# A change to a kernel

A Trainium2 kernel in raw Bass. Each change is traced through the code before it is run; then its result is given, and at the end why.

## The inputs

From the reference program:

~~~python
kernel_name = 'mk_flamingo_gated_d1_seqx_r4_0a0707'
~~~

The reference program's inputs, by name, type and shape:

~~~text
x: float32 [4, 1024, 256]
ctx_768: float32 [4, 154, 192]
mask_BxS2_bk0: bool [4, 154]
g_xattn: float32 [1]
g_ffn: float32 [1]
L0_xattn_W_q: float32 [256, 512]
L0_xattn_W_k: float32 [192, 512]
L0_xattn_W_v: float32 [192, 512]
L0_xattn_W_o: float32 [512, 256]
L0_xattn_b_o: float32 [256]
L0_ffn_gate_w: float32 [32, 256]
L0_ffn_e_bias: float32 [32]
L0_ffn_up_w: float32 [32, 128, 256]
L0_ffn_down_w: float32 [32, 256, 128]
L0_ffn_shared_up_w: float32 [512, 256]
L0_ffn_shared_down_w: float32 [256, 512]
~~~

## The kernel

This version passes the check below. Parts that the changes do not touch are left out, as marked.

~~~python
from contextlib import ExitStack
import concourse.bass as bass
from concourse import mybir
F32 = mybir.dt.float32
BF16 = mybir.dt.bfloat16
I32 = mybir.dt.int32
U32 = mybir.dt.uint32
U8 = mybir.dt.uint8
ALU = mybir.AluOpType
ACT = mybir.ActivationFunctionType
AX_X = mybir.AxisListType.X
P = 128
EPS = 1e-5
BIG = 3.0e38
RSQRT_MAGIC = 1597463007.0
ROUTED_SCALE = 2.5
N_TOK, D = 4096, 256
NB, J = 4, 154
NH, DH, INNER = 8, 64, 512
KC, MC = D // P, INNER // P
NE, NG, GE, TOPG, TOPK = 32, 8, 4, 4, 6
NT = N_TOK // P
TB = 4
NBLK = NT // TB
JP = 160
NCH = NH * JP // P
N_WIN = 8
BANK_H = (3, 2, 3)
BANK_0 = (0, 3, 5)
HALVES = ((0, 4), (1, 5), (2, 6), (3, 7))
REGION = N_TOK + P
N_TILES = 224
N_PAIRS = N_TILES // 2
DUMMY = NE * REGION
WIN = P + J + P
V_SIZE = N_WIN * P
V_AT = NT * D
K_AT = V_AT + NB * V_SIZE
PROB_AT = K_AT + MC * NB * J
Q_AT = PROB_AT + NCH * P
ATT_AT = Q_AT + MC * P
TAIL = NE * 512
RING_BANKS = (0, 1, 2, 3, 4, 5, 7)
FIRST_Q = 11
HEAD_ORDER = ((0, 0), (1, 1), (0, 1), (1, 2), (2, 2), (3, 3), (2, 3), (3, 4), (4, 5), (5, 6), (4, 6), (5, 7), (6, 7),
              (7, 8), (6, 8), (7, 9))
# ... lines 47 to 53 stand in the diff
ROW_0 = DUMMY - TOPK * N_TOK
EARLY, EARLY_PAIRS, XT_EARLY = 8, 8, 6
SEG_END = (EARLY, EARLY, 12, 16, 20, 24, 28, 30, 31, NT)
NSEG = len(SEG_END)
NTAB = -(-NSEG // 4)
C_ALL = C_UP + 4 * NTAB
TABLES = [(4 * a, min(4, NSEG - 4 * a) * NE) for a in range(NTAB)]
DONE = [-(-((TOPK * P * t + NE * (P - 1)) // P) // 2) for t in SEG_END[:-1]]
assert (TOPK * P * EARLY - NE * (P - 1)) // P >= 2 * EARLY_PAIRS
PART_READY = {0: DONE[1], 8: DONE[2], 12: DONE[3], 16: DONE[4], 20: DONE[5], 24: DONE[6]}
PART_LOAD = {DONE[1] + 5 + 12 * t // 5: t for t in range(24)}
PART_LOAD.update({DONE[6] + 5 + 2 * i: 24 + i for i in range(4)})
STORED = sum(p + 13 < N_PAIRS for p in PART_LOAD)
N_EARLY, N_LAST = len(PART_LOAD), NT - SEG_END[6]
ROWS_T, UP, DOWN = 1, 3, 5
LATE = [(i, s) for i in range(FULL, NBLK) for s in range(8) if i >= GAP or s >= 4][:-TB]
SHARED_STEP = {1 + 27 * k // 7: task for k, task in enumerate(LATE)}
def flamingo_block(nc, x, ctx_t, mask, g_xattn, g_ffn, w_q, w_k, w_v, w_o, b_o, gate_t, e_bias,
                   w_sh, w_moe, consts, out):
    x_tiles = x.rearrange("(t p) d -> p t d", p=P)
    out_tiles = out.rearrange("(t p) d -> t p d", p=P)
    rows = nc.dram_tensor("routed_rows", [DUMMY + NE * P + P, ROW], F32, kind="Internal").ap()
    parts = nc.dram_tensor("token_parts", [TOPK * N_TOK + N_TILES * P, D], F32, kind="Internal").ap()
    part_tiles = parts[0:TOPK * N_TOK, :].rearrange("(t p k) d -> t p (k d)", p=P, k=TOPK)
    with ExitStack() as ctx:
        def sb(name, shape, dt):
            return ctx.enter_context(nc.sbuf_tensor(name, shape, dt))
# ... lines 81 to 83 left out
        x_all = sb("x_all", [P, NT, D], F32)
        big = sb("big", [P, TAIL + 4 * TB * P + TB * ROW + 432], F32)
        x_in = big[:, 0:V_AT].rearrange("p (t d) -> p t d", t=NT)
        v_all = [big[:, V_AT + b * V_SIZE:V_AT + (b + 1) * V_SIZE] for b in range(NB)]
# ... lines 88 to 95 left out
        cst = sb("cst", [P, C_ALL], F32)
        ident = cst[:, C_EYE:C_EYE + P]
        iota_e = cst[:, C_IOTA:C_IOTA + NE]
        base_e = cst[:, C_BASE:C_BASE + NE]
        iota_t = cst[:, C_TILE:C_TILE + N_TILES]
        bias_e = sb("bias_e", [P, NE], F32)
        bias_o = sb("bias_o", [P, D], F32)
        gates = sb("gates", [P, 2], F32)
        tanh_g = sb("tanh_g", [P, 2], F32)
        tri_bf = sb("tri_bf", [P, P], BF16)
        ones_bf = sb("ones_bf", [P, P], BF16)
        pad_row = sb("pad_row", [P, ROW], F32)
        st1 = sb("st1", [P, 4, 6], F32)
        mv1 = sb("mv1", [P, NT, 2], F32)
        rstd1 = sb("rstd1", [P, NT], F32)
        nwt = sb("nwt", [P, 3, NT], F32)
        st2 = sb("st2", [P, 6], F32)
        mask_bf = sb("mask_bf", [P, NB, J], BF16)
        mv2 = sb("mv2", [P, 2 * TB, 2], F32)
        rstd2 = sb("rstd2", [P, TB], F32)
        x_n1 = sb("x_n1", [P, 2, D], F32)
        x1t = sb("x1t", [P, KC, P], F32)
        x_n2 = sb("x_n2", [P, 8, ROW], F32)
        mid = sb("mid", [P, 12 * ROW + 2 * 1024], F32)
        ring = mid[:, 0:12 * ROW].rearrange("p (r j d) -> p r j d", r=6, j=2)
        hid = sb("hid", [P, 2, 4, TB * P], F32)
        h_late = hid[:, 1, :, :]
        h_odd = big[:, TAIL:TAIL + 4 * TB * P].rearrange("p (s n) -> p s n", s=4)
        h_shared = [h_late, h_odd] * 3 + [h_late, h_late]
        x_n2b = big[:, TAIL + 4 * TB * P:TAIL + 4 * TB * P + TB * ROW].rearrange("p (t d) -> p t d", t=TB)
        hid_0 = hid[:, 0, :, :].rearrange("p s n -> p (s n)")
        att = sb("att", [P, 3 * NCH * P], F32)
        prob = [att[:, 0:NCH * P], att[:, NCH * P:2 * NCH * P], big[:, PROB_AT:Q_AT]]
# ... lines 129 to 136 stand in the diff
        sums = big[:, 0:N_LAST * TOPK * D].rearrange("p (r k d) -> p r k d", r=N_LAST, k=TOPK)
        parts_sb = [a.rearrange("p (k d) -> p k d", k=TOPK) for a in (
            big[:, TAIL:TAIL + TOPK * D], big[:, TAIL + TOPK * D:TAIL + 2 * TOPK * D],
            x_n2[:, :, :].rearrange("p t d -> p (t d)")[:, 0:TOPK * D])]
        nmax = sb("nmax", [P, 2, NH], F32)
        esum = sb("esum", [P, 2, NH], F32)
        rsum = sb("rsum", [P, 2, NH], F32)
        exp_t = sb("exp_t", [P, P], F32)
        score = sb("score", [P, TB, NE], F32)
        biased = sb("biased", [P, TB, NE], F32)
        mx = sb("mx", [P, TB, 16], F32)
        mn = sb("mn", [P, TB, 16], F32)
        grp = sb("grp", [P, 4, TB, NG], F32)
        best = sb("best", [P, TB, 8], F32)
        group_2 = sb("group_2", [P, TB, 12], F32)
# ... lines 152 to 168 stand in the diff
        run_d = sb("run_d", [P, NE], F32)
        run_h = sb("run_h", [P, NE], F32)
# ... lines 171 to 189 stand in the diff
        skip = sb("skip", [P, NTAB], F32)
        row_i = sb("row_i", [1, N_TILES], I32)
        exp_i = sb("exp_i", [1, N_TILES], I32)
        end_i = sb("end_i", [1, NE], I32)
        flat = hid[:, :, :, :].rearrange("p a s n -> p (a s n)")
        wk, wv, wq, wo = [flat[:, i * 1024:(i + 1) * 1024].rearrange("p (c n) -> p c n", c=n)
                          for i, n in enumerate((2, 2, KC, MC))]
        ctx_w = mid[:, 0:2 * NB * WIN].rearrange("p (c b w) -> p c b w", c=2, b=NB)
        s_x = [sem(f"x_loaded_{i}") for i in range(4)]
        s_wk = sem("key_weights_loaded")
        s_wv = sem("value_weights_loaded")
        s_ctx = [sem(f"context_loaded_{i}") for i in range(2)]
        s_wq = sem("query_output_weights_loaded")
        s_const = sem("constants_loaded")
        s_mrow = sem("mask_row_loaded")
        s_sh = sem("shared_weights_loaded")
        s_we = [sem(f"expert_weights_loaded_{i}") for i in range(3)]
        s_clr = sem("buffers_cleared")
        s_ready = sem("constants_ready")
        s_tanh = sem("tanh_ready")
        s_mask = sem("mask_row_ready")
# ... lines 211 to 246 left out
        s_sel = sem("selection_ready")
        s_rk = sem("rank_psum")
        s_rkr = sem("rank_taken")
        s_slot = sem("slots_ready")
# ... lines 251 to 265 left out
        s_pick = sem("row_weights_ready")
# ... lines 267 to 274 left out
        def normed_blk(b):
            return norm_sets[b % 3 if b < NBLK - 1 else 3]
        def normed(t):
            return normed_blk(t // TB)[:, t % TB, :]
        def xt(p):
            return xt_early[p % 2] if p < XT_EARLY else xt_late[:, p % 2, :]
        block = ctx.enter_context(nc.Block())
        def map_groups():
            for b in range(0, NB, 2):
# ... lines 284 to 292 left out
        def _(sp):
# ... lines 294 to 301 left out
            sp.dma_start(rows[DUMMY:DUMMY + NE * P, :].rearrange("(t p) d -> p t d", p=P),
                         pad_row[:].unsqueeze(1).broadcast_to([P, NE, ROW])).then_inc(s_zf, 16)
# ... lines 304 to 310 left out
            regs = [[sp.alloc_register(f"sp_row_{i}_{j}") for j in range(4)] for i in range(4)]
            for q in range(NE // 4):
                sp.load(regs[q % 4], end_i[0:1, 4 * q:4 * q + 4])
                for j in range(4):
                    at = sp.snap(regs[q % 4][j], min_val=0, max_val=DUMMY)
                    sp.dma_start(rows[bass.ds(at, P), :], pad_row[:]).then_inc(s_zf, 16)
# ... lines 317 to 320 left out
            def load_rows(p):
                if p % 2 == 0:
                    sp.load(regs[p // 2 % 4], row_i[0:1, 2 * p:2 * p + 4])
                if p >= 6:
                    sp.wait_ge(s_step, ROWS_T + p - 6)
                    sp.wait_ge(s_pick, (p - 6) // 2 + 1)
                for j in range(2):
                    at = sp.snap(regs[p // 2 % 4][p % 2 * 2 + j], min_val=0, max_val=DUMMY + NE * P)
                    sp.dma_start(ring[:, p % 6, j, :], rows[bass.ds(at, P), :]).then_inc(s_ld[p % 6], 16)
# ... lines 330 to 352 left out
        def _(pool):
            for c in range(2):
                nc.gpsimd.memset(ctx_w[:, c, :, 0:P], 0.0)
                nc.gpsimd.memset(ctx_w[:, c, :, P + J:WIN], 0.0)
            for r in range(3):
                nc.gpsimd.memset(prob[r].rearrange("p (h j) -> p h j", h=NH)[:, :, J:JP], 0.0)
            nc.gpsimd.memset(pad_row[:], 0.0)
            for r in range(3):
                nc.gpsimd.memset(norm_sets[r][:, :, R_BASE:ROW], 0.0)
# ... lines 362 to 373 left out
            def normalise(T):
                pool.wait_ge(s_rs, T + 1)
                p3 = prob[T % 3].rearrange("p (h j) -> p h j", h=NH)[:, :, 0:J]
                nc.gpsimd.tensor_tensor(p3, p3, rsum[:, T % 2, :].unsqueeze(2).broadcast_to([P, NH, J]),
                                        ALU.mult).then_inc(s_pn, 1)
# ... lines 379 to 386 left out
            def scatter(i):
                t, k = i // TOPK, i % TOPK
                if t % TB == 0 and k == 0:
                    pool.wait_ge(s_slot, t // TB + 1)
                nc.gpsimd.indirect_dma_start(
                    rows, bass.IndirectOffsetOnAxis(ap=slots[:, t, k:k + 1], axis=0), normed(t), None
# ... lines 393 to 408 left out
            for p in range(N_PAIRS):
                pool.wait_ge(s_ey[p % 2], p // 2 + 1)
                pool.wait_ge(s_step, min(DOWN + p + 1, N_PAIRS + 4))
                for j in range(2):
                    nc.gpsimd.indirect_dma_start(
                        parts, bass.IndirectOffsetOnAxis(ap=place[:, p // 2 % 8, p % 2 * 2 + j:p % 2 * 2 + j + 1], axis=0),
                        y_sb[p % 8][:, j * D:(j + 1) * D], None,
                        bounds_check=bound, oob_is_err=False).then_inc(s_ys[p % 8], 16)
        @block.scalar
        def _(act):
            A = nc.scalar
            for b in range(0, NB, 2):
                for c in range(2):
                    act.dma_start(ctx_w[:, c, b:b + 2, P:P + J],
                                  ctx_t[:, c, b * J:(b + 2) * J].rearrange("p (b j) -> p b j", b=2)).then_inc(s_ctx[b // 2], 16)
            act.dma_start(gates[:, 0:1], g_xattn.partition_broadcast(P)).then_inc(s_const, 16)
            act.dma_start(gates[:, 1:2], g_ffn.partition_broadcast(P)).then_inc(s_const, 16)
            act.dma_start(cst[:], consts).then_inc(s_const, 16)
# ... lines 427 to 429 left out
            act.dma_start(mask_u8, mask.rearrange("b j -> (b j)").partition_broadcast(P)).then_inc(s_mrow, 16)
            act.wait_ge(s_const, 16 * 6)
            A.activation(tanh_g[:], gates[:], ACT.Tanh).then_inc(s_tanh, 1)
# ... lines 433 to 439 left out
            for g, (kind, b, n) in enumerate(groups):
# ... lines 441 to 448 left out
                if g == 8:
                    act.wait_ge(s_wq, 32)
                    A.activation(wo, wo, ACT.Copy, scale=tanh_g[:, 0:1]).then_inc(s_wos, 1)
                if kind == "k":
                    A.activation(k_all[:, n, 2 * b * J:2 * (b + 1) * J], ps[:, bank, 0:2 * J], ACT.Copy,
                                 scale=DH ** -0.5).then_inc(s_ma, 1)
                else:
                    A.activation(v_all[b][:, 512 * n:512 * n + 512], ps[:, bank, :], ACT.Copy).then_inc(s_ma, 1)
            def exps(T, q):
# ... lines 458 to 460 left out
                for i in range(BANK_H[q]):
                    h = BANK_0[q] + i
                    ins = A.activation(prob[T % 3][:, h * JP:h * JP + J], ps[:, q, i * J:(i + 1) * J], ACT.Exp,
                                       bias=nmax[:, T % 2, h:h + 1], accum_out=esum[:, T % 2, h:h + 1])
                ins.then_inc(s_exp, 1)
            def normalise(T):
                act.wait_ge(s_rs, T + 1)
                for h in range(NH):
                    p1 = prob[T % 3][:, h * JP:h * JP + J]
                    ins = A.activation(p1, p1, ACT.Copy, scale=rsum[:, T % 2, h:h + 1])
# ... lines 471 to 503 left out
            def logits_exp(b):
# ... lines 505 to 507 left out
                A.activation(exp_t[:], ps[:, 5, 0:P], ACT.Exp, scale=-1.0).then_inc(s_le, 1)
# ... lines 509 to 543 left out
                act.wait_ge(s_step, ROWS_T + p)
                if p == XT_EARLY:
                    act.wait_ge(s_sca[1], 16 * 24 * 3)
                A.activation(xt(p), ps[:, p % 2, :], ACT.Copy).then_inc(s_xts, 1)
            regs = [[act.alloc_register(f"act_exp_{i}_{j}") for j in range(4)] for i in range(2)]
            def copy_up(p):
                if p == 0:
                    act.wait_ge(s_row, 1)
                    for i in range(3):
                        act.wait_ge(s_we[i], 16)
                if p % 2 == 0:
                    act.load(regs[p // 2 % 2], exp_i[0:1, 2 * p:2 * p + 4])
                for j in range(2):
                    e = act.snap(regs[p // 2 % 2][p % 2 * 2 + j], min_val=0, max_val=NE - 1)
                    ins = A.activation(w_up[p % 2][:, j, :], w_exp[:, bass.ds(e, 1), 0:256].rearrange("p a n -> p (a n)"), ACT.Copy)
                ins.then_inc(s_ewu, 1)
            def save_out(p):
                act.wait_ge(s_step, DOWN + p)
                act.wait_ge(s_pick, p // 2 + 1)
                if p == 6:
                    act.wait_ge(s_sca[1], 16 * 24 * 2)
                if p >= 8:
# ... lines 566 to 572 stand in the diff
                    for i in range(8):
                        act.wait_ge(s_ys[i], 32 * -(-(PART_READY[t] - i) // 8))
                if t == 0:
                    act.wait_ge(s_dn2, 4)
                if t >= 3:
                    act.wait_ge(s_fin, t - 2)
                act.dma_start(parts_sb[t % 3].rearrange("p k d -> p (k d)"), part_tiles[t]).then_inc(s_pl[t % 3], 16)
            for p in range(2):
                save_rows_t(p)
                copy_up(p)
            for p in range(N_PAIRS + 2):
                if p + 2 < N_PAIRS:
                    save_rows_t(p + 2)
                    copy_up(p + 2)
                if p >= 2 and p % 2 == 0:
                    save_out(p - 2)
                if p in SHARED_STEP and SHARED_STEP[p][1] < 4:
                    hidden_late(*SHARED_STEP[p])
                if p in PART_LOAD:
                    load_parts(PART_LOAD[p])
            for t in range(NT - N_LAST, NT):
# ... lines 594 to 596 left out
        def _(dve):
            V = nc.vector
            def newton(var, y, a, half, tmp):
                V.tensor_scalar(a, var, EPS, None, ALU.add)
                V.tensor_scalar(half, var, EPS, -0.5, ALU.add, ALU.mult)
                dve.drain()
                V.tensor_scalar(tmp.bitcast(I32), a.bitcast(I32), 1, None, ALU.logical_shift_right)
                dve.drain()
                V.tensor_scalar(y.bitcast(I32), tmp.bitcast(I32), -1.0, RSQRT_MAGIC, ALU.mult, ALU.add)
                dve.drain()
                for _ in range(3):
                    V.tensor_tensor(a, y, y, ALU.mult)
                    dve.drain()
                    V.tensor_tensor(a, a, half, ALU.mult)
                    dve.drain()
                    V.scalar_tensor_tensor(y, a, 1.5, y, ALU.add, ALU.mult)
                    dve.drain()
# ... lines 614 to 616 left out
            V.tensor_scalar(mask_bf[:].rearrange("p b j -> p (b j)"), mask_u8, -1.0, BIG / DH, ALU.add, ALU.mult).then_inc(s_mask, 1)
            V.tensor_copy(tri_bf[:], cst[:, C_TRI:C_TRI + P])
            V.tensor_scalar(bias_o[:], bias_o[:], tanh_g[:, 0:1], None, ALU.mult)
            dve.wait_ge(s_clr, 1)
            V.memset(pad_row[:, R_BASE:R_BASE + 1], 1.0).then_inc(s_ready, 1)
# ... lines 622 to 628 left out
            def norm_in_scale(a, b):
                dve.drain()
                n = slice(a, b)
                newton(mv1[:, n, 1], rstd1[:, n], nwt[:, 0, n], nwt[:, 1, n], nwt[:, 2, n])
            def norm_in(T):
                if T >= 2:
                    dve.wait_ge(s_hx, T - 1)
                V.tensor_scalar(x_n1[:, T % 2, :], x_in[:, T, :], mv1[:, T, 0:1], rstd1[:, T:T + 1],
                                ALU.subtract, ALU.mult).then_inc(s_xn1, 1)
            for g, (kind, b, n) in enumerate(groups):
# ... lines 639 to 642 left out
                if kind == "k":
                    V.tensor_scalar(k_all[:, n, 2 * b * J:2 * (b + 1) * J], ps[:, bank, 0:2 * J], DH ** -0.5, None,
                                    ALU.mult).then_inc(s_mv, 1)
# ... lines 646 to 656 left out
                    norm_in_scale(4, 8)
            def maxima(T, q):
                if q == 0:
                    dve.wait_ge(s_sc, T + 1)
                h, n = BANK_0[q], BANK_H[q]
                V.tensor_reduce(nmax[:, T % 2, h:h + n], ps[:, q, 0:n * J].rearrange("p (a j) -> p a j", a=n),
                                op=ALU.max, axis=AX_X, negate=True).then_inc(s_max, 1)
            def invert(T):
                dve.wait_ge(s_exp, 3 * T + 3)
                V.reciprocal(rsum[:, T % 2, :], esum[:, T % 2, :]).then_inc(s_rs, 1)
            def normalise(T):
                p3 = prob[T % 3].rearrange("p (h j) -> p h j", h=NH)[:, :, 0:J]
                V.tensor_tensor(p3, p3, rsum[:, T % 2, :].unsqueeze(2).broadcast_to([P, NH, J]), ALU.mult).then_inc(s_pnv, 1)
            def residual(T):
                dve.wait_ge(s_av, T + 1)
                dve.wait_ge(s_xb, T + 1)
                V.tensor_tensor(x_all[:, T, :], ps[:, 7, 0:D], x_all[:, T, :], ALU.add).then_inc(s_x1, 1)
                dve.drain()
                V.bn_stats(st2[:], x_all[:, T, :])
                dve.drain()
                V.bn_aggr(mv2[:, T % (2 * TB), :], st2[:])
# ... lines 678 to 720 stand in the diff
                for i in range(TB):
                    T = TB * b + i
                    V.tensor_scalar(normed(T)[:, 0:D], x_all[:, T, :], mv[:, i, 0:1], rstd2[:, i:i + 1],
                                    ALU.subtract, ALU.mult).then_inc(s_xn2, 1)
            def add_shared(i, h):
                dve.wait_ge(s_dn, 2 * i + h + 1)
                x2 = x_all[:, TB * i + 2 * h:TB * i + 2 * h + 2, :].rearrange("p t d -> p (t d)")
                V.scalar_tensor_tensor(x2, ps[:, 6 + h, :], tanh_g[:, 1:2], x2, ALU.mult, ALU.add).then_inc(s_acc, 1)
            def add_late(t):
                dve.wait_ge(s_dn2, t - TB * FULL + 1)
                V.scalar_tensor_tensor(x_all[:, t, :], ps[:, 5, t % 2 * D:(t % 2 + 1) * D], tanh_g[:, 1:2], x_all[:, t, :],
                                       ALU.mult, ALU.add).then_inc(s_acc2, 1)
            first, other, low, chosen = [grp[:, i, :, :] for i in range(4)]
            def router_groups(b):
                dve.wait_ge(s_lt, b + 1)
                V.tensor_scalar(score[:].rearrange("p t e -> p (t e)"), ps[:, 5, 0:P], 1.0, None, ALU.add)
                dve.drain()
                V.reciprocal(score[:], score[:])
                dve.drain()
                V.tensor_tensor(biased[:], score[:], bias_e[:].unsqueeze(1).broadcast_to([P, TB, NE]), ALU.add)
                dve.drain()
# ... lines 742 to 752 left out
            def router_select(b):
                for i in range(TB):
                    V.max(best[:, i, :], group_2[:, i, :])
                dve.drain()
                V.memset(best[:, :, TOPG:8], -BIG)
                dve.drain()
                for i in range(TB):
                    V.match_replace(group_r[:, i, :], best[:, i, :], group_2[:, i, :], -2.0e38)
                dve.drain()
                V.tensor_tensor(chosen, group_r[:, :, 0:NG], group_2[:, :, 0:NG], ALU.not_equal)
                dve.drain()
                V.tensor_tensor(masked[:, :, 0:NE].rearrange("p t (g e) -> p t g e", g=NG),
                                biased[:].rearrange("p t (g e) -> p t g e", g=NG),
                                chosen.unsqueeze(3).broadcast_to([P, TB, NG, GE]), ALU.mult)
                dve.drain()
                V.tensor_scalar(masked[:, :, 0:NE], masked[:, :, 0:NE], 0.0, None, ALU.add)
                dve.drain()
                for i in range(TB):
                    V.max(best[:, i, :], masked[:, i, :])
                dve.drain()
                V.memset(best[:, :, TOPK:8], -BIG)
                dve.drain()
                for i in range(TB):
                    V.match_replace(masked_r[:, i, :], best[:, i, :], masked[:, i, :], -2.0e38)
# ... lines 777 to 782 stand in the diff
                V.tensor_reduce(run_d[:], sel[:].rearrange("p t e -> p e t"), op=ALU.add, axis=AX_X)
# ... lines 784 to 796 stand in the diff
                    V.tensor_tensor(run[:, seg * NE:(seg + 1) * NE], live, sel[:, 3, :], ALU.subtract)
                if TB * b + 2 in SEG_END:
                    seg = SEG_END.index(TB * b + 2) + 1
                    V.tensor_tensor(run[:, seg * NE:(seg + 1) * NE], live, run_h[:], ALU.subtract)
                if TB * (b + 1) in SEG_END[:-1]:
                    seg = SEG_END.index(TB * (b + 1)) + 1
# ... lines 803 to 830 stand in the diff
                        maxima(T, q)
                if T - 1 in DVE_NORM:
                    dve.drain()
                    normalise(T - 1)
                if T < 6:
                    stats(8 + 4 * T)
                    stats(10 + 4 * T)
                if T == 2:
                    norm_in_scale(8, 20)
                if T == 5:
                    norm_in_scale(20, NT)
                if T >= 3:
                    residual(T - 3)
                if T + 2 < NT:
                    norm_in(T + 2)
                if T % 4 == 1 and T >= 9:
                    router_slots((T - 9) // 4)
                if T == NT + 2:
                    V.memset(x_n2c[:, :, R_BASE:ROW], 0.0)
                if T % 4 == 2 and T >= 6:
                    norm_out((T - 6) // 4)
                if T % 4 == 3 and T >= 7:
                    router_groups((T - 7) // 4)
                if T % 4 == 0 and T >= 8:
                    router_select((T - 8) // 4)
                if T < NT:
                    invert(T)
            add_shared(0, 0)
            add_shared(0, 1)
            router_groups(7)
# ... lines 861 to 867 stand in the diff
            V.tensor_tensor(tiles_i, ps[:, 4, 0:4 * NTAB], cst[:, C_UP:C_UP + 4 * NTAB], ALU.add)
            dve.drain()
            V.tensor_scalar(tiles_i, tiles_i, 7, None, ALU.logical_shift_right)
            dve.drain()
            V.tensor_copy(tiles_c.rearrange("p s a n -> p (s a n)"), tiles_i)
            dve.drain()
            V.tensor_tensor(tiles_bf[:], tiles_c[:, 0, :, :], tiles_c[:, 1, :, :], ALU.subtract)
            V.tensor_tensor(tiles_f, tiles_c[:, 0, :, :], tiles_c[:, 1, :, :], ALU.subtract).then_inc(s_til, 1)
            V.tensor_scalar(spill, iota_t, float(P), cst[:, C_PAD:C_PAD + 1], ALU.mult, ALU.add)
            dve.drain()
            V.tensor_scalar(tile_key[:], spill, float(ROW_0 + 1 - TOPK * N_TOK), None, ALU.add)
            dve.wait_ge(s_cum, 1)
            V.tensor_copy(cum[:], ps[:, 4, 64:64 + 2 * NTAB:2])
            dve.drain()
            V.tensor_tensor(excl[:], cum[:], tiles_f[:, :, 0], ALU.subtract)
            V.tensor_tensor(skip[:], tiles_c[:, 0, :, 0], cum[:], ALU.subtract)
            dve.drain()
            for a, (_, n) in enumerate(TABLES):
                V.tensor_scalar(skip_m[0:n, a * P:(a + 1) * P], skip[0:n, a:a + 1].broadcast_to([n, P]), float(P),
                                cst[0:n, C_SEG:C_SEG + 1], ALU.mult, ALU.add)
                V.tensor_scalar(inside[0:n, a, 0:N_TILES], cst[0:n, C_TILE:C_TILE + N_TILES], excl[0:n, a:a + 1], None, ALU.is_ge)
            dve.drain()
            for a, (_, n) in enumerate(TABLES):
                V.scalar_tensor_tensor(inside[0:n, a, 0:N_TILES], cst[0:n, C_TILE:C_TILE + N_TILES], cum[0:n, a:a + 1],
                                       inside[0:n, a, 0:N_TILES], ALU.is_lt, ALU.mult).then_inc(s_pst, 1)
            dve.wait_ge(s_tab, 1)
            V.tensor_tensor(tile_key[:], tile_key[:], ps[:, 5, 0:N_TILES], ALU.add)
            V.tensor_copy(exp_i[:], ps[0:1, 5, 256:256 + N_TILES])
            dve.drain()
# ... lines 897 to 903 stand in the diff
                        dve.wait_ge(s_ys[p % 8], 32 * (p // 8 - 1))
                r = ring[:, 2 * q % 6:2 * q % 6 + 2, :, :].rearrange("p a j d -> p (a j) d")
                V.tensor_tensor(is_e[:], r[:, :, R_ID:R_ID + TOPK], tile_key[:, 4 * q:4 * q + 4].unsqueeze(2).broadcast_to([P, 4, TOPK]),
# ... lines 907 to 918 stand in the diff
                V.tensor_scalar(r, h, 0.0, None, ALU.max)
                dve.drain()
                V.scalar_tensor_tensor(h_t[:, p % 2, :], h, 0.0, r, ALU.max, ALU.mult).then_inc(s_eht, 1)
            def save_out(p):
                dve.wait_ge(s_step, DOWN + p)
                if p == 7:
# ... lines 925 to 931 stand in the diff
            def add_parts(t, step):
                g = parts_sb[t % 3]
                if step == 0:
                    dve.wait_ge(s_pl[t % 3], 16 * (t // 3 + 1))
                    V.tensor_tensor(g[:, 0:3, :], g[:, 0:3, :], g[:, 3:6, :], ALU.add)
                elif step == 1:
                    V.tensor_tensor(g[:, 0, :], g[:, 0, :], g[:, 1, :], ALU.add)
                    V.tensor_tensor(x_all[:, t, :], x_all[:, t, :], g[:, 2, :], ALU.add)
                else:
                    V.tensor_tensor(x_all[:, t, :], x_all[:, t, :], g[:, 0, :], ALU.add).then_inc(s_fin, 1)
            for p in range(N_PAIRS + 2):
                if p < N_PAIRS:
                    relu_square(p)
                if p >= 3 and p % 2:
                    save_out(p - 2)
                if p % 2 == 0 and p < N_PAIRS:
                    pick_rows(p // 2)
                if p in SHARED_STEP and SHARED_STEP[p][1] >= 4:
                    add_late(TB * SHARED_STEP[p][0] + SHARED_STEP[p][1] - 4)
                for step in (2, 1, 0):
                    if p - 3 - step in PART_LOAD:
# ... lines 953 to 962 left out
            for t in range(NT - N_LAST, NT):
# ... lines 964 to 970 left out
                V.tensor_tensor(x_all[:, t, :], ps[:, t % 4, 0:D], x_all[:, t, :], ALU.add).then_inc(s_fin, 1)
        @block.tensor
        def _(pe):
# ... lines 974 to 976 left out
            def normed_1_t(T):
# ... lines 978 to 982 left out
                for c in range(KC):
                    ins = nc.tensor.transpose(ps[:, 6, c * P:(c + 1) * P], x_n1[:, T % 2, c * P:(c + 1) * P], ident)
# ... lines 985 to 992 left out
            for g, (kind, b, n) in enumerate(groups):
# ... lines 994 to 996 left out
                if kind == "k":
                    if n == 0:
                        pe.wait_ge(s_ctx[b], 32)
                    for c in range(2):
                        ins = M(ps[:, bank, 0:2 * J], wk[:, c, n * P:(n + 1) * P], ctx_w[:, c, 2 * b:2 * b + 2, P:P + J],
# ... lines 1002 to 1025 left out
            def mask_row(b, q):
                r = slice(0, DH) if q == 0 else slice(DH, 2 * DH)
                return M(ps[:, q, 0:BANK_H[q] * J].rearrange("p (h j) -> p h j", j=J), ones_bf[r, :],
                         mask_bf[r, b:b + 1, :].broadcast_to([DH, BANK_H[q], J]), start=True, stop=False,
                         skip_group_check=True)
            def head(b, m, half):
                h = HALVES[m][half]
                q = 0 if h < BANK_0[1] else 1 if h < BANK_0[2] else 2
                r = slice(half * DH, (half + 1) * DH)
                at = (h - BANK_0[q]) * J
                return M(ps[:, q, at:at + J], q_t[r, m, :], k_all[r, m, b * J:(b + 1) * J], start=False, stop=True,
                         skip_group_check=True)
            def scores(T):
                b = T // (NT // NB)
# ... lines 1040 to 1073 left out
            def heads_out(T):
                b = T // (NT // NB)
                if T >= 1:
                    pe.wait_ge(s_x1, T)
                for i, (h, c) in enumerate(HEAD_ORDER):
# ... lines 1079 to 1081 left out
                    ins = M(ps[h % 2 * DH:(h % 2 + 1) * DH, 7, h // 2 * P:(h // 2 + 1) * P], v_all[b][:, at:at + DH],
                            prob_t[:, c * P:(c + 1) * P], start=c * P <= h * JP, stop=(c + 1) * P >= h * JP + J,
# ... lines 1084 to 1086 left out
            def attn_out(T):
# ... lines 1088 to 1090 left out
                for m in range(MC):
                    ins = M(ps[:, 7, 0:D], att_t[:, m * P:(m + 1) * P], wo[:, m, :], start=m == 0, stop=m == MC - 1,
# ... lines 1093 to 1117 left out
            def ranks(b):
                pe.wait_ge(s_sel, b + 1)
                if b >= 1:
                    pe.wait_ge(s_slot, b)
                o = ps[:, 5, 0:P].rearrange("p (t e) -> p t e", t=TB)
                M(o, tri_bf[:], sel[:], start=True, stop=False, skip_group_check=True)
                M(o, ones_bf[:], live.unsqueeze(1).broadcast_to([P, TB, NE]), start=False, stop=False, skip_group_check=True)
                for i in range(TB - 1):
                    ins = M(o[:, i + 1:TB, :], ones_bf[:], sel[:, i:i + 1, :].broadcast_to([P, TB - 1 - i, NE]),
# ... lines 1127 to 1141 left out
            def down(i, h):
# ... lines 1143 to 1148 left out
                for t in (2 * h, 2 * h + 1):
                    for s in range(4):
                        ins = M(ps[:, 6 + h, t % 2 * D:(t % 2 + 1) * D], h_shared[i][:, s, t * P:(t + 1) * P], down_sh[:, s, :],
# ... lines 1152 to 1160 left out
            def down_late(t):
# ... lines 1162 to 1166 left out
                for s in range(4):
                    ins = M(ps[:, 5, t % 2 * D:(t % 2 + 1) * D], h[:, s, t % TB * P:(t % TB + 1) * P], down_sh[:, s, :],
# ... lines 1169 to 1216 left out
            pe.wait_ge(s_slot, NBLK)
            for a, (s, n) in enumerate(TABLES):
                for i in range(2):
                    at = 2 * (i * NTAB + a)
# ... lines 1221 to 1225 left out
            for a, (_, n) in enumerate(TABLES):
# ... lines 1227 to 1229 left out
                ins = M(ps[0:n, 4, at:at + 2], cst[0:n, C_CUM:C_CUM + n], tiles_f[0:n, a, :], start=a == 0, stop=True,
# ... lines 1231 to 1234 left out
            for a, (_, n) in enumerate(TABLES):
                pe.wait_ge(s_pst, a + 1)
                M(ps[:, 5, 0:N_TILES], skip_m[0:n, a * P:(a + 1) * P], inside[0:n, a, 0:N_TILES], start=a == 0,
                  stop=a == NTAB - 1, skip_group_check=True)
            for a, (_, n) in enumerate(TABLES):
                ins = M(ps[0:2, 5, 256:256 + N_TILES], cst[0:n, C_EXP:C_EXP + 2], inside[0:n, a, 0:N_TILES], start=a == 0,
                        stop=a == NTAB - 1, skip_group_check=True)
# ... lines 1242 to 1249 left out
            regs = [[pe.alloc_register(f"pe_exp_{i}_{j}") for j in range(4)] for i in range(2)]
# ... lines 1251 to 1259 left out
            def expert(p, j):
                return pe.snap(regs[p // 2 % 2][p % 2 * 2 + j], min_val=0, max_val=NE - 1)
            def expert_up(p):
                pe.wait_ge(s_xts, p + 1)
                pe.wait_ge(s_ewu, p + 1)
                for j in range(2):
                    for c in range(KC):
                        ins = M(ps[:, 2 + p % 2, j * P:(j + 1) * P], w_up[p % 2][:, j, c * P:(c + 1) * P],
# ... lines 1268 to 1270 left out
            def expert_down(p):
                if p % 2 == 0:
                    pe.load(regs[p // 2 % 2], exp_i[0:1, 2 * p:2 * p + 4])
# ... lines 1274 to 1278 left out
                for j in range(2):
                    e = expert(p, j)
                    ins = M(ps[:, 6 + p % 2, j * D:(j + 1) * D], h_t[:, p % 2, j * P:(j + 1) * P],
                            w_exp[:, bass.ds(e, 1), 256:512].rearrange("p a n -> p (a n)"),
# ... lines 1283 to 1302 left out
            for t in range(N_LAST):
                pe.wait_ge(s_pl2[t], 16)
                for k in range(2, TOPK):
                    ins = M(ps[:, t, 0:D], ident, sums[:, t, k, :], start=k == 2, stop=k == TOPK - 1)
# ... lines 1307 to 1309 left out
def kernel(x, ctx_768, mask_BxS2_bk0, g_xattn, g_ffn, L0_xattn_W_q, L0_xattn_W_k, L0_xattn_W_v, L0_xattn_W_o,
# ... lines 1311 to 1330 left out
    sdn = np.asarray(L0_ffn_shared_down_w).reshape(D, 4, P).transpose(2, 1, 0).reshape(P, -1)
# ... lines 1332 to 1343 left out
    consts[NE:2 * NE, C_UP + 2 * NTAB:C_UP + 2 * NTAB + 2] = 0
    consts[:, C_DST:C_UP] = (np.arange(P)[:, None, None] * TOPK + np.arange(TB)[:, None] * P * TOPK + np.arange(TOPK)).reshape(P, -1)
    arrays = {
        "x": x.reshape(-1, D),
        "ctx_t": by_rows(np.asarray(ctx_768).transpose(2, 0, 1).reshape(-1, NB * J), 2),
# ... lines 1349 to 1354 left out
        "w_sh": np.concatenate([sup, sdn], axis=1),
        "w_moe": np.concatenate([ups, downs], axis=2),
# ... lines 1357 to 1368 left out
~~~

## The check

Each version is built for the chip and then run in the instruction-level simulator with its race detector on. The run must end, and the outputs must be finite and agree with the reference within bounds. A version can fail by a data race, a semaphore race, a deadlock, NaN or inf, wrong values, a read of memory that it has not written, or a refusal by the build. The simulator fills memory that was never written with NaN and refuses most reads of bytes that still belong to an earlier tile.

## Change 1, to the kernel above

~~~diff
--- before.py
+++ after.py
@@ -47,7 +47,7 @@
 C_EYE, C_IOTA, C_BASE, C_TRI, C_CUM, C_TILE, C_EXP, C_SEG, C_PAD, C_DST = 0, 128, 160, 192, 320, 448, 672, 673, 674, 675
 C_UP = C_DST + TB * TOPK
 PAUSE = 320
-R_ID, R_W, R_TO, R_BASE, ROW = D, D + TOPK, D + 2 * TOPK, D + 3 * TOPK, D + 3 * TOPK + 2
+R_ID, R_W, R_TO, R_BASE, ROW = D, D + TOPK, D + TOPK + NE, D + 2 * TOPK + NE, D + 2 * TOPK + NE + 2
 GAP, FULL = 5, 3
 DVE_NORM = tuple(t for t in range(10, NT) if t % 4 in (2, 3))
 ACT_NORM = tuple(t for t in range(10, NT) if t % 4 in (0, 1))
@@ -129,8 +129,8 @@
         x_n2c = att[:, 0:TB * ROW].rearrange("p (t d) -> p t d", t=TB)
         prob_t = att[:, 2 * NCH * P:3 * NCH * P]
         xt_late = att[:, 0:1024].rearrange("p (r n) -> p r n", r=2)
-        h_t = att[:, 1616:2128].rearrange("p (r n) -> p r n", r=2)
-        w_up = [att[:, i:i + 512].rearrange("p (j n) -> p j n", j=2) for i in (1104, 2128)]
+        h_t = att[:, 1720:2232].rearrange("p (r n) -> p r n", r=2)
+        w_up = [att[:, i:i + 512].rearrange("p (j n) -> p j n", j=2) for i in (1208, 2232)]
         x2t = [a.rearrange("p (c n) -> p c n", c=KC) for a in (
             hid_0[:, 0:1024], hid_0[:, 1024:2048], mid[:, 0:1024], mid[:, 1024:2048], mid[:, 2048:3072],
             mid[:, 12 * ROW:12 * ROW + 1024], mid[:, 12 * ROW + 1024:12 * ROW + 2048], att[:, 2816:3840])]
@@ -152,17 +152,16 @@
         group_r = sb("group_r", [P, TB, 12], F32)
         masked = sb("masked", [P, TB, NE + 2], F32)
         masked_r = sb("masked_r", [P, TB, NE + 2], F32)
-        hot = sb("hot", [P, TB, TOPK, NE], F32)
-        picked = sb("picked", [P, TB, TOPK, NE], F32)
-        relu = [hot[:, :, :, :].rearrange("p t k e -> p (t k e)")[:, 0:256], x_n1[:, 0, :]]
-        xt_early = [picked[:, :, :, :].rearrange("p t k e -> p (t k e)")[:, 0:512],
-                    hot[:, :, :, :].rearrange("p t k e -> p (t k e)")[:, 256:768]]
+        scratch = [sb(f"scratch_{i}", [P, n], F32) for i, n in enumerate((768, 512))]
+        relu = [scratch[0][:, 0:256], x_n1[:, 0, :]]
+        xt_early = [scratch[1][:, 0:512],
+                    scratch[0][:, 256:768]]
         y_sb = [hid_0[:, i * 512:(i + 1) * 512] for i in range(4)] + [
-            hot[:, :, :, :].rearrange("p t k e -> p (t k e)")[:, 256:768],
-            picked[:, :, :, :].rearrange("p t k e -> p (t k e)")[:, 0:512],
+            scratch[0][:, 256:768],
+            scratch[1][:, 0:512],
             x_n2[:, :, :].rearrange("p t d -> p (t d)")[:, TOPK * D:TOPK * D + 512],
             big[:, TAIL + 2 * TOPK * D:TAIL + 2 * TOPK * D + 512]]
-        mask_u8 = picked[:, :, :, :].rearrange("p t k e -> p (t k e)")[:, 0:NB * J // 4].bitcast(U8)
+        mask_u8 = scratch[1][:, 0:NB * J // 4].bitcast(U8)
         sel = sb("sel", [P, TB, NE], BF16)
         run = sb("run", [P, (NSEG + 1) * NE], BF16)
         live = run[:, NSEG * NE:(NSEG + 1) * NE]
@@ -171,19 +170,19 @@
         total = sb("total", [P, TB], F32)
         key = sb("key", [P, TB, NE], F32)
         slots = sb("slots", [P, NT, TOPK], U32)
-        weight = sb("weight", [P, TB, TOPK], F32)
         tile_key = sb("tile_key", [P, N_TILES], F32)
         to_spill = sb("to_spill", [P, 4], F32)
         is_e = sb("is_e", [P, 4, TOPK], F32)
-        pick = sb("pick", [P, 4, 2, TOPK], F32)
-        pair_w = sb("pair_w", [P, 8, 4, 2], F32)
+        pick = sb("pick", [P, 4, TOPK], F32)
+        picked_to = sb("picked_to", [P, 4], F32)
+        pair_w = sb("pair_w", [P, 8, 4], F32)
         place = sb("place", [P, 8, 4], U32)
         tiles_i = x_n1[:, 0, 0:4 * NTAB].bitcast(I32)
         tiles_f = x_n1[:, 0, 16:16 + 2 * NTAB].rearrange("p (a n) -> p a n", a=NTAB)
         spill = x_n1[:, 1, 0:N_TILES]
         tiles_c = x1t[:, 0, 0:4 * NTAB].rearrange("p (s a n) -> p s a n", s=2, a=NTAB)
         inside = att[:, 1536:1536 + NTAB * 256].rearrange("p (a n) -> p a n", a=NTAB)
-        skip_m = sb("skip_m", [P, NTAB * P], F32)
+        skip_m = scratch[0][:, 0:NTAB * P]
         tiles_bf = sb("tiles_bf", [P, NTAB, 2], BF16)
         cum = sb("cum", [P, NTAB], F32)
         excl = sb("excl", [P, NTAB], F32)
@@ -566,7 +565,7 @@
                     act.wait_ge(s_ys[p % 8], 32 * (p // 8))
                 for j in range(2):
                     ins = A.activation(y_sb[p % 8][:, j * D:(j + 1) * D], ps[:, 6, j * D:(j + 1) * D], ACT.Copy,
-                                       scale=pair_w[:, p // 2 % 8, j, 0:1])
+                                       scale=pair_w[:, p // 2 % 8, j:j + 1])
                 ins.then_inc(s_ey[0], 1)
             def load_parts(t):
                 if t in PART_READY:
@@ -678,43 +677,8 @@
             def norm_out(b):
                 mv, y = mv2[:, b % 2 * TB:(b % 2 + 1) * TB, :], rstd2[:]
                 a, half, tmp = [nwt[:, i, 0:TB] for i in range(3)]
-                r, w = normed_blk(max(b - 1, 0)), weight[:]
-                dve.drain()
-                V.tensor_scalar(a, mv[:, :, 1], EPS, None, ALU.add)
-                V.tensor_scalar(half, mv[:, :, 1], EPS, -0.5, ALU.add, ALU.mult)
-                if b >= 1:
-                    V.tensor_reduce(w, picked[:], op=ALU.add, axis=AX_X)
-                    V.tensor_scalar(r[:, :, R_TO:R_TO + TOPK], cst[:, C_DST:C_DST + TB * TOPK].rearrange("p (t k) -> p t k", t=TB),
-                                    float(TB * (b - 1) * P * TOPK), None, ALU.add)
-                dve.drain()
-                V.tensor_scalar(tmp.bitcast(I32), a.bitcast(I32), 1, None, ALU.logical_shift_right)
-                if b >= 1:
-                    V.tensor_reduce(total[:], w, op=ALU.add, axis=AX_X)
-                dve.drain()
-                V.tensor_scalar(y.bitcast(I32), tmp.bitcast(I32), -1.0, RSQRT_MAGIC, ALU.mult, ALU.add)
-                if b >= 1:
-                    V.tensor_scalar(total[:], total[:], 1e-20, None, ALU.add)
-                dve.drain()
-                V.tensor_tensor(a, y, y, ALU.mult)
-                if b >= 1:
-                    V.reciprocal(total[:], total[:])
-                dve.drain()
-                V.tensor_tensor(a, a, half, ALU.mult)
-                if b >= 1:
-                    V.tensor_scalar(total[:], total[:], tanh_g[:, 1:2], ROUTED_SCALE, ALU.mult, ALU.mult)
-                dve.drain()
-                V.scalar_tensor_tensor(y, a, 1.5, y, ALU.add, ALU.mult)
-                if b >= 1:
-                    V.tensor_tensor(r[:, :, R_W:R_W + TOPK], w, total[:].unsqueeze(2).broadcast_to([P, TB, TOPK]),
-                                    ALU.mult).then_inc(s_slot, 1)
-                dve.drain()
-                for _ in range(2):
-                    V.tensor_tensor(a, y, y, ALU.mult)
-                    dve.drain()
-                    V.tensor_tensor(a, a, half, ALU.mult)
-                    dve.drain()
-                    V.scalar_tensor_tensor(y, a, 1.5, y, ALU.add, ALU.mult)
-                    dve.drain()
+                dve.drain()
+                newton(mv[:, :, 1], y, a, half, tmp)
                 if 3 <= b < NBLK - 1:
                     dve.wait_ge(s_x2p, b - 2)
                     dve.wait_ge(s_sca[b % 3], 16 * 24 * (b // 3))
@@ -777,6 +741,14 @@
                 dve.drain()
                 V.tensor_tensor(sel[:], masked_r[:, :, 0:NE], masked[:, :, 0:NE], ALU.not_equal).then_inc(s_sel, 1)
             def router_slots(b):
+                r = normed_blk(b)
+                w = r[:, :, R_W:R_W + NE]
+                dve.drain()
+                V.tensor_tensor(w, score[:], sel[:], ALU.mult)
+                V.tensor_scalar(r[:, :, R_TO:R_TO + TOPK], cst[:, C_DST:C_DST + TB * TOPK].rearrange("p (t k) -> p t k", t=TB),
+                                float(TB * b * P * TOPK), None, ALU.add)
+                dve.drain()
+                V.tensor_reduce(total[:], w, op=ALU.add, axis=AX_X)
                 dve.wait_ge(s_rk, b + 1)
                 V.tensor_tensor(key[:], ps[:, 5, 0:P].rearrange("p (t e) -> p t e", t=TB),
                                 base_e.unsqueeze(1).broadcast_to([P, TB, NE]), ALU.add).then_inc(s_rkr, 1)
@@ -784,13 +756,16 @@
                 if TB * b + 2 in SEG_END:
                     V.tensor_tensor(run_h[:], sel[:, 2, :], sel[:, 3, :], ALU.add)
                 dve.drain()
+                V.tensor_scalar(total[:], total[:], 1e-20, None, ALU.add)
                 V.tensor_tensor(key[:], key[:], sel[:], ALU.mult)
                 V.tensor_tensor(live, live, run_d[:], ALU.add)
                 dve.drain()
+                V.reciprocal(total[:], total[:])
                 for i in range(TB):
                     V.max(best[:, i, :], key[:, i, :])
                 dve.drain()
-                V.tensor_copy(normed_blk(b)[:, :, R_ID:R_ID + TOPK], best[:, :, 0:TOPK])
+                V.tensor_scalar(total[:], total[:], tanh_g[:, 1:2], ROUTED_SCALE, ALU.mult, ALU.mult)
+                V.tensor_copy(r[:, :, R_ID:R_ID + TOPK], best[:, :, 0:TOPK])
                 V.tensor_scalar(slots[:, TB * b:TB * b + TB, :], best[:, :, 0:TOPK], -1.0, None, ALU.add)
                 if TB * b + 3 in SEG_END:
                     seg = SEG_END.index(TB * b + 3) + 1
@@ -803,28 +778,8 @@
                     V.tensor_copy(run[:, seg * NE:(seg + 1) * NE], live)
                     if TB * (b + 1) == EARLY:
                         V.tensor_copy(run[:, (seg + 1) * NE:(seg + 2) * NE], live)
-                V.tensor_tensor(hot[:], key[:].unsqueeze(2).broadcast_to([P, TB, TOPK, NE]),
-                                best[:, :, 0:TOPK].unsqueeze(3).broadcast_to([P, TB, TOPK, NE]), ALU.is_equal)
-                dve.drain()
-                V.tensor_tensor(picked[:], hot[:], score[:].unsqueeze(2).broadcast_to([P, TB, TOPK, NE]), ALU.mult)
-                dve.drain()
-            def router_weights(b):
-                r = normed_blk(b)
-                w = weight[:]
-                V.tensor_reduce(w, picked[:], op=ALU.add, axis=AX_X)
-                V.tensor_scalar(r[:, :, R_TO:R_TO + TOPK], cst[:, C_DST:C_DST + TB * TOPK].rearrange("p (t k) -> p t k", t=TB),
-                                float(TB * b * P * TOPK), None, ALU.add)
-                dve.drain()
-                V.tensor_reduce(total[:], w, op=ALU.add, axis=AX_X)
-                dve.drain()
-                V.tensor_scalar(total[:], total[:], 1e-20, None, ALU.add)
-                dve.drain()
-                V.reciprocal(total[:], total[:])
-                dve.drain()
-                V.tensor_scalar(total[:], total[:], tanh_g[:, 1:2], ROUTED_SCALE, ALU.mult, ALU.mult)
-                dve.drain()
-                V.tensor_tensor(r[:, :, R_W:R_W + TOPK], w, total[:].unsqueeze(2).broadcast_to([P, TB, TOPK]),
-                                ALU.mult).then_inc(s_slot, 1)
+                dve.drain()
+                V.tensor_tensor(w, w, total[:].unsqueeze(2).broadcast_to([P, TB, NE]), ALU.mult).then_inc(s_slot, 1)
             for T in range(NT + 3):
                 if T < NT:
                     for q in range(3):
@@ -861,7 +816,6 @@
             router_select(7)
             add_shared(1, 0)
             router_slots(7)
-            router_weights(7)
             add_shared(1, 1)
             dve.wait_ge(s_cnt, 1)
             V.scalar_tensor_tensor(end_i[:], ps[0:1, 4, 32:32 + NE], -1.0, base_e[0:1, :], ALU.add, ALU.add).then_inc(s_end, 1)
@@ -897,7 +851,9 @@
             V.tensor_scalar(row_i[:], tile_key[0:1, :], -1.0, None, ALU.add).then_inc(s_row, 1)
             add_shared(2, 0)
             add_shared(2, 1)
+            regs = [[dve.alloc_register(f"dve_exp_{i}_{j}") for j in range(4)] for i in range(2)]
             def pick_rows(q):
+                dve.load(regs[q % 2], exp_i[0:1, 4 * q:4 * q + 4])
                 for p in (2 * q, 2 * q + 1):
                     dve.wait_ge(s_ld[p % 6], 32 * (p // 6 + 1))
                     if q >= 8:
@@ -907,12 +863,14 @@
                                 ALU.is_equal)
                 V.tensor_tensor(to_spill[:], r[:, :, R_BASE], spill[:, 4 * q:4 * q + 4], ALU.mult)
                 dve.drain()
-                V.tensor_tensor(pick[:], r[:, :, R_W:R_W + 2 * TOPK].rearrange("p a (c k) -> p a c k", c=2),
-                                is_e[:].unsqueeze(2).broadcast_to([P, 4, 2, TOPK]), ALU.mult)
-                dve.drain()
-                V.tensor_reduce(pair_w[:, q % 8, :, :], pick[:], op=ALU.add, axis=AX_X)
-                dve.drain()
-                V.tensor_tensor(place[:, q % 8, :], pair_w[:, q % 8, :, 1], to_spill[:], ALU.add).then_inc(s_pick, 1)
+                V.tensor_tensor(pick[:], r[:, :, R_TO:R_TO + TOPK], is_e[:], ALU.mult)
+                for j in range(4):
+                    e = dve.snap(regs[q % 2][j], min_val=0, max_val=NE - 1)
+                    V.tensor_copy(pair_w[:, q % 8, j:j + 1], r[:, j, R_W:R_W + NE][:, bass.ds(e, 1)])
+                dve.drain()
+                V.tensor_reduce(picked_to[:], pick[:], op=ALU.add, axis=AX_X)
+                dve.drain()
+                V.tensor_tensor(place[:, q % 8, :], picked_to[:], to_spill[:], ALU.add).then_inc(s_pick, 1)
             def relu_square(p):
                 dve.wait_ge(s_step, UP + p)
                 h, r = ps[:, 2 + p % 2, 0:256], relu[p % 2]
@@ -925,7 +883,7 @@
                     dve.wait_ge(s_sca[2], 16 * 24 * 2)
                 if p >= 8:
                     dve.wait_ge(s_ys[p % 8], 32 * (p // 8))
-                w = pair_w[:, p // 2 % 8, 2:4, 0]
+                w = pair_w[:, p // 2 % 8, 2:4]
                 V.tensor_tensor(y_sb[p % 8].rearrange("p (j d) -> p j d", j=2),
                                 ps[:, 7, :].rearrange("p (j d) -> p j d", j=2),
                                 w.unsqueeze(2).broadcast_to([P, 2, D]), ALU.mult).then_inc(s_ey[1], 1)
~~~

### Trace

1. Hunks in order.
   - Constants: R_ID=256, R_W=262 (now 32 wide), R_TO=294, R_BASE=300, ROW=302 (was 276).
   - `h_t` and `w_up` move inside `att`.
   - `hot` and `picked` become `scratch` (768 and 512 floats), with `relu`, `xt_early`, `y_sb[4]`, `y_sb[5]` and `mask_u8` on top.
   - `weight` goes, `pick` and `pair_w` shrink, `picked_to` is new, and `skip_m` becomes `scratch[0][:, 0:384]`.
   - ACT `save_out` has a new scale operand.
   - `norm_out` loses the interleaved weights of block b-1 and calls `newton`.
   - `router_slots` gains the weights and the `s_slot` increment; `router_weights` goes.
   - `pick_rows` reads expert registers and copies one column; DVE `save_out` takes `pair_w` as [P,2].

2. Row layout. 262+32=294, 294+6=300, and R_BASE plus two makes 302, so no fields overlap. Pool's memset of `R_BASE:ROW` covers 300 and 301 for sets 0 to 2, and `V.memset(x_n2c[:, :, R_BASE:ROW], 0.0)` does it for the fourth. Columns 0:256 come from `norm_out`, 256:262 from the R_ID copy, 262:294 from `w`, and 294:300 from R_TO. A scattered row is therefore fully written, with no NaN column.

3. Layout of `att` (3840 floats).
   - `x_n2c` ends at 4·302=1208, `w_up[0]` is 1208:1720, `h_t` 1720:2232, `w_up[1]` 2232:2744, and `x2t[7]` starts at 2816. All are disjoint.
   - `x_n2c` stays inside `prob[0]` (0:1280), whose last user is T=30; `residual(31)` waits `s_av` 32 before the memset at T=34.
   - `inside` (1536:2304) overlaps `w_up` and `h_t`. `copy_up(0)` waits `s_row`, which follows DVE's `s_tab` wait, so the table matmuls have finished. `h_t` comes later, behind `s_step`.

4. Layout of `big`, `x_n2` and `mid`.
   - `x_n2b` is TAIL+2048 to TAIL+3256. `y_sb[7]` is TAIL+3072 to +3584, inside the new end +3688. They overlap, but `save_out(7)` waits `s_sca[2]` at 768, which is blocks 2 and 5, the only users of set 2.
   - `y_sb[6]` is `x_n2` 1536:2048, inside set 1 (1208:2416). `save_out(6)` waits `s_sca[1]` at 768 (blocks 1 and 4), and block 7 uses `x_n2c`.
   - `mid`: the ring ends at 3624, where `x2t[5]` starts, and `ctx_w` is 3280. Ring pairs overlap `x2t[2..4]` (0:3072), but `LATE` runs hidden steps (s below 4) only for i≥5, outside the ring. The earlier shared reads are in lines left out.

5. Space in floats. `mid` grows by 312, `big` 104, `x_n2` 208, `pad_row` 26: +650. Scratch against `hot` and `picked` saves 256, `skip_m` 384, `weight` 24, `pair_w` 32, `pick` net of `picked_to` 20: −716. The total falls.

6. Scratch aliases. `relu[0]` 0:256, `xt_early[1]` and `y_sb[4]` 256:768 in `scratch[0]`, and `xt_early[0]`, `y_sb[5]`, `mask_u8` in `scratch[1]`, sit as they did in `hot` and `picked`. The new occupant is `skip_m`, 0:384. Can ACT's `xt(1)` or DVE's `relu[0]` overwrite it before PE reads it? `xt(1)` waits `s_step` ≥ 2, and PE reaches its pair steps after the table matmuls in program order. PE matmuls complete in order by the Trainium skill's TensorE page, so `skip_m` has been read by then. `relu[0]` is behind `s_step` ≥ 3. DVE writes `skip_m` after `s_cum`, and `router_slots` no longer touches the buffer. `mask_u8` is in the other scratch. Closed.

7. `norm_out`. The old text did one Newton step and then two more; `newton` does three with the same EPS, −0.5 factor, shift and magic. The argument order is var, y, a, half, tmp and matches. It ends in a drain before `rstd2` is read.

8. `router_slots(b)`, first trip T=9, b=0. `router_groups(0)` ran at T=7 and `router_select(0)` at T=8; `score` is next rewritten at T=11 and `sel` at T=12. `w = score*sel` mixes fp32 and bf16 inputs as `key*sel` does, all starting at partition 0.
   - The chain is w, drain, `tensor_reduce` into `total`, drain, +1e-20, drain, reciprocal, drain, times tanh and 2.5, drain, `w*total`. The Trainium skill's VectorE page says same-engine read-after-write is unsafe bare; each link here has a drain.
   - Values: six ones in `sel`, so expert column e holds score_e/sum·2.5·tanh and the others 0.

9. Is set b%3 free when `w` is written? For b=3 (T=21), `norm_out(3)` at T=18 waited `s_sca[0]` ≥ 384, all 24 scatters of block 0. For b=7 the set is `x_n2c`, used once.

10. `s_slot`. It was raised by `norm_out(1..7)` and `router_weights(7)`, eight times; now by `router_slots(0..7)`, eight times. The drain before the last multiply completes the R_ID, R_TO, `slots`, `live` and `run` writes, so Pool's `scatter`, PE's `ranks(b)` (waits b) and the tables (wait 8) see everything. The increment comes earlier than before, so no wait is starved. `s_rk` is still answered by `ranks(b)`, needing `s_sel` b+1 and `s_slot` b, both earlier on DVE.

11. `pick_rows(q)` register load. q=0 loads `exp_i[0:4]`, q=27 loads 108:112, q=55 loads 220:224, within 224. Does the sequencer load see `exp_i`? The copy is followed by a drain and the `s_row` increment, and `relu_square(0)` before `pick_rows(0)` waits `s_step` ≥ 3, which needs rows loaded through `row_i`, hence `s_row`. Ordered. The load and snap have the form ACT and PE use.

12. Dynamic read. `r` is [P,4,302]; `r[:, j, 262:294]` indexed by `ds(e,1)`, e from 0 to 31, is a [P,1] SBUF read into `pair_w[:, q%8, j:j+1]`, the same shape. Partitions still come from dim 0, and only a free offset is in the register. `s_ld` for both pairs is waited before it, and `s_pick` comes after two drains, so SP's ring reuse (`s_pick` ≥ (p-6)//2+1) cannot overtake the copies.

13. Does dropping `is_e` from the weight alter values? A pad row has zeros in R_W, so weight 0, and R_BASE=1 sends it to `spill`. A real row in expert e's region was scattered because e was chosen, so column e is its weight. Counts are shifted by 7 per segment after the `C_UP` add, and each expert's rows end in pads written from `end_i`. Unused tiles lie outside every table row, giving expert 0 and pad rows: weight 0. The host fill of `C_EXP` is left out; the same `exp_i` already picks `w_exp`.

14. `place`. `pick` is [P,4,6]=R_TO·is_e, the reduce gives [P,4], plus `to_spill`, as before. At q≥8 the `s_ys` waits cover reuse of `pair_w` and `place`. ACT's scale [P,1] and DVE's [P,2] broadcast are legal, both after `s_pick` or the drains.

15. Weighing. No certain fault was found. The riskiest new access is the register-indexed column read with `exp_i` on DVE, closed by `dve.wait_ge(s_step, UP + p)` before it and the drains before `s_pick`. Next is `skip_m` over `xt_early[1]`, closed by `act.wait_ge(s_step, ROWS_T + p)`. What remains is the left-out early shared path and the builder's handling of the chained dynamic slice. A pass is expected.

Verdict before the run: it passes the check (chance of passing: 83 in 100).

### Result

The version passed the check. It also gave the right result on a Trainium2 chip.

## Why change 1 passed

A near version failed with a data race:

~~~text
RaceCondition: Single-core race (core 0)
READ(sel) without proper synchronization with prior op WRITE(sel) which is DVE instruction #917, but this READ is only synchronized with DVE instructions through #916.
Prior Instruction I-9034 : DVE TensorTensor out=[dt.bfloat16@sel_set:[[128, 128], [1, 128]]] in=[dt.float32@masked_r_set:[[136, 128], [34, 4], [1, 32]], dt.float32@masked_set:[[136, 128], [34, 4], [1, 32]]] op=AluOpType.not_equal  update:S[selection_ready]++1
Current Instruction I-9037 : DVE TensorTensor out=[dt.float32@att_set+262:[[3840, 128], [302, 4], [1, 32]]] in=[dt.float32@score_set:[[128, 128], [1, 128]], dt.bfloat16@sel_set:[[128, 128], [1, 128]]] op=AluOpType.mult 
~~~

From that version to this one:

~~~diff
--- before.py
+++ after.py
@@ -744,4 +744,5 @@
                 r = normed_blk(b)
                 w = r[:, :, R_W:R_W + NE]
+                dve.drain()
                 V.tensor_tensor(w, score[:], sel[:], ALU.mult)
                 V.tensor_scalar(r[:, :, R_TO:R_TO + TOPK], cst[:, C_DST:C_DST + TB * TOPK].rearrange("p (t k) -> p t k", t=TB),
~~~

The easiest place to break was the first product in `router_slots`: `V.tensor_tensor(w, score[:], sel[:], ALU.mult)`. The change adds a read of `sel` ahead of `dve.wait_ge(s_rk, b + 1)`. Before the change, the printed reads of `sel` there followed that wait. PE raises `s_rk` for ranks that wait on `s_sel`, so the write was ordered through PE. The `dve.drain()` before the product now does that work.

The near version lacks only that drain. Its message names the pair: I-9034 writes `sel`, and I-9037 reads it into `att_set+262` with row 302, which is `x_n2c`, so block 7. In the tail only `add_shared(1, 0)` stands between `router_select(7)` and `router_slots(7)`, and it has no drain. The reader was therefore synchronized only through #916, while the write is #917. In the loop, `residual(T - 3)` drains between the two calls, so blocks 0 to 6 were likely covered anyway.

The rule comes from the message: program order on DVE does not order this read. The Trainium skill's VectorE page also calls a bare same-engine read-after-write unsafe, but says one intervening DVE op removed the stale read, and `add_shared` is one. Harm to the near version on a chip is unclear: not run.

The trace in hindsight. The forecast was right. Step 8 came closest, but it followed b=0 only and began its chain at `w`. It never traced the tail, where the opening drain is the sole order between the `sel` write and its read. Steps 11 and 6 closed the accesses that step 15 ranked riskiest, and the near run shows a different one mattered.

The space change recounts to +650 and −716, and `s_slot` to eight increments either way.

Step 13's unused tiles and `C_EXP`, step 4's early shared reads and set layout, and step 15's chained dynamic slice rested on left-out lines or the builder. The pass settles that the slice builds and that values agree for these inputs.

To carry over. When a read is added or moved ahead of the semaphore wait that indirectly ordered such reads, check what orders it after its same-engine writer at every call, including the unrolled tail, where drains that the loop supplies may be missing.
